# Linear-attention layer followed by a 2-of-4 sparse gated feed-forward block

A Trainium2 kernel in Tile, and a series of changes to it. Each change is traced through the code, then its result is given.

The kernel walks 16 steps, two head-group passes over eight 128-token chunks, and at each one projects q, k and v, attends four key/value groups with a running state, and applies the output projection. The projections and the feed-forward products use seven-product Strassen runs on TensorE, written as generators that, until attention ends, share the four `mm` slots of `ps_mm`. Queries and, except in the last step, attention outputs are transposed in 32 by 32 blocks on VectorE and finished by a store to DRAM and a rearranged load. Until attention ends, PE, Pool and SP keep the order in which the code issues their work, while ScalarE and most VectorE work is scheduled freely; data dependences and slot releases order the rest. The feed-forward part opens its first pools on the right side during step 14 and runs gate, up, 2-of-4 selection and down for four blocks of 512 tokens.

## The inputs

The reference program's inputs, by name, type and shape:

~~~text
L0_attn_x: float32 [2, 1024, 512]
L0_attn_Wq: float32 [2048, 512]
L0_attn_Wk: float32 [512, 512]
L0_attn_Wv: float32 [512, 512]
L0_attn_Wo: float32 [512, 2048]
L0_ffn_w_gate: float32 [512, 2048]
L0_ffn_w_up: float32 [512, 2048]
L0_ffn_w_down: float32 [2048, 512]
~~~

## The kernel

This version passes the check below.

~~~python
from contextlib import ExitStack
from functools import partial
import concourse.bass as bass
import concourse.tile as tile
from concourse import mybir
from concourse._compat import with_exitstack
from concourse.masks import make_identity
F32 = mybir.dt.float32
BF16 = mybir.dt.bfloat16
AF = mybir.ActivationFunctionType
ALU = mybir.AluOpType
PSUM = bass.MemoryType.PSUM
P = 128
B, S, DM = 2, 1024, 512
H, KVH, HD = 16, 4, 128
REP = H // KVH
DFF = 2048
NIC = DM // P
NC = S // P
NT = B * NC
NJB = DFF // 512
NM = NT // 4
LN_EPS = 1e-5
DEN_EPS = 1e-6
FACTORS = {1: (0, 0), 2: (1, 1), 3: (4, 2), 4: (2, 6), 5: (6, 3), 6: (3, 4), 7: (5, 5)}
@with_exitstack
def kernel_body(
    ctx: ExitStack,
    tc: tile.TileContext,
    x: bass.AP,
    wq: bass.AP,
    wk: bass.AP,
    wv: bass.AP,
    wo: bass.AP,
    w_gate: bass.AP,
    w_up: bass.AP,
    w_down: bass.AP,
    rope: bass.AP,
    out: bass.AP,
):
    nc = tc.nc
    const = ctx.enter_context(tc.tile_pool(name="const", bufs=1))
    small = ctx.enter_context(tc.tile_pool(name="small", bufs=3))
    dram = ctx.enter_context(tc.tile_pool(name="dram", bufs=1, space=bass.MemoryType.DRAM))
    eps = const.tile([P, 1], F32, name="eps")
    nc.gpsimd.memset(eps, LN_EPS)
    ident = const.tile([P, P], F32, name="ident")
    make_identity(nc, ident)
    causal = const.tile([P, P], F32, name="causal")
    nc.gpsimd.memset(causal, 1.0)
    nc.gpsimd.affine_select(
        out=causal,
        in_=causal,
        compare_op=ALU.is_ge,
        fill=0.0,
        base=0,
        pattern=[[1, P]],
        channel_multiplier=-1,
    )
    gu_dram = [
        [dram.tile([P, 7, 512], F32, name=f"gs{jb}"), dram.tile([P, 7, 512], F32, name=f"us{jb}")]
        for jb in range(NJB)
    ]
    d_dram = dram.tile([P, 7, NJB, 512], F32, name="d_dram")
    wkv_dram = dram.tile([P, 7, 2, 256], F32, name="wkv_dram")
    wq_dram = dram.tile([P, 7, 2, 512], F32, name="wq_dram")
    wo_dram = dram.tile([P, 7, 4, 256], F32, name="wo_dram")
    xf_dram = [dram.tile([P, 7, 2, P], F32, name=f"xf{c}") for c in range(NC)]
    qb_dram, ob_dram = (
        [[dram.tile([P, 4 * P], F32, name=f"{of}{k}{i}") for i in range(4)] for k in range(2)]
        for of in ("qb", "ob")
    )
    y_dram = [dram.tile([P, B, DM], F32, name=f"y{c}") for c in range(NC)]
    x2_dram = [dram.tile([P, B, DM], F32, name=f"x2_{c}") for c in range(NC)]
    def columns(w, j):
        return w[:, j * 512 : (j + 1) * 512].rearrange("(c p) o -> p c o", p=P)
    def layernorm_stats(src, tag):
        st = small.tile([P, 2, nc.vector.BN_STATS_DIM], F32, tag=f"st{tag}", name="st")
        nc.vector.bn_stats(st[:, 0, :], src)
        return st
    def layernorm_scale(src, tag, st=None):
        if st is None:
            st = layernorm_stats(src, tag)[:, 0:1, :]
        else:
            nc.vector.bn_stats(st[:, 1, :], src)
        mv = small.tile([P, nc.vector.BN_AGGR_DIM], F32, tag=f"mv{tag}", name="mv")
        nc.vector.bn_aggr(mv, st)
        rs = small.tile([P, 1], F32, tag=f"rs{tag}", name="rs")
        nc.scalar.activation(rs, mv[:, 1:2], AF.Sqrt, bias=eps)
        nc.vector.reciprocal(rs, rs)
        return mv[:, 0:1], rs
    def normalize(dst, src, mean, rs):
        nc.vector.tensor_scalar(dst, src, mean, rs, ALU.subtract, ALU.mult)
    def strassen(pools, shape, product, c11, c12, c22, done, split=False):
        psum, keeps = pools
        def bank(name):
            t = psum.tile([P, 512], F32, tag="mm", name=name)
            return t[:, 0 : shape[1] * shape[2]].rearrange("p (h d) -> p h d", d=shape[2])
        def keep(b, name):
            t = keeps.tile(shape, F32, tag="keep", name=name)
            nc.scalar.copy(t, b)
            return t
        b = bank("cb")
        product(b, 1, True)
        s1 = keep(b, "u1")
        yield
        a = bank("ca")
        product(a, 2, True)
        nc.vector.tensor_tensor(c11, s1, a, ALU.add)
        yield
        product(b, 6, False)
        s2 = keep(b, "u2")
        yield
        rows = range(shape[1]) if split else [slice(0, shape[1])]
        es = [bank("ce")[:, r] for r in rows]
        e = es if split else es[0]
        product(e, 5, True)
        yield
        product(b, 7, False)
        s3 = keep(b, "u3")
        for r, er in zip(rows, es):
            nc.vector.tensor_tensor(c22[:, r], s3[:, r], er, ALU.add)
        yield
        product(b, 4, False)
        done(b)
        yield
        product(e, 3, False)
        for r, er in zip(rows, es):
            nc.vector.tensor_tensor(c12[:, r], s2[:, r], er, ALU.add)
        yield
    def together(*runs):
        live = list(runs)
        while live:
            live = [r for r in live if next(r, live) is not live]
    pool = {}
    half = [P, 2, 256]
    def place(m, tt):
        return tt // 2, 2 * m + tt % 2
    def combinations(t, b11, b12, b21, b22, engine=None):
        nc.vector.tensor_tensor(t[:, 0], b12, b11, ALU.subtract)
        nc.vector.tensor_tensor(t[:, 1], b22, t[:, 0], ALU.subtract)
        nc.vector.tensor_tensor(t[:, 2], b21, t[:, 1], ALU.subtract)
        (engine or nc.gpsimd).tensor_tensor(b12, b22, b12, ALU.subtract)
        return [b11, b21, b22, t[:, 0], t[:, 1], b12, t[:, 2]]
    def load_x2(m):
        xts = []
        for c in range(2 * m, 2 * m + 2):
            t = pool["fx"].tile([P, B, DM], F32, tag="fx", name="fx")
            nc.sync.dma_start(out=t, in_=x2_dram[c])
            xts.append(t)
        return [xts[tt % 2][:, tt // 2, :] for tt in range(4)]
    def ffn_normalize(xts):
        xns = []
        for tt in range(4):
            mean, rs = layernorm_scale(xts[tt], "f")
            xn = pool["ln"].tile([P, NIC, P], F32, tag="ln", name="fxn")
            normalize(xn.rearrange("p c d -> p (c d)"), xts[tt], mean, rs)
            xns.append(xn)
        return xns
    def ffn_input(xns, psum, tag, engine=None):
        xnT = pool["xs"].tile([P, NIC, 4 * P], F32, tag="fxnT", name="fxnT")
        for tt in range(4):
            pt = psum.tile([P, NIC, P], F32, tag=tag, name="psx")
            for j in range(NIC):
                nc.tensor.transpose(pt[:, j, :], xns[tt][:, j, :], ident)
            nc.scalar.copy(xnT[:, :, tt * P : (tt + 1) * P], pt)
            yield
        t = pool["xs"].tile([P, 3, 2, 256], F32, tag="fxt", name="fxt")
        yield combinations(
            t,
            xnT[:, 0:2, 0:256],
            xnT[:, 0:2, 256:512],
            xnT[:, 2:4, 0:256],
            xnT[:, 2:4, 256:512],
            engine,
        )
    def load_gu(weights, i):
        w = pool["ring"].tile([P, 2, 2, P], F32, tag="gu", name="wgu")
        of = weights[:, FACTORS[i][0], :]
        nc.sync.dma_start(out=w.rearrange("p k j c -> p (k j c)"), in_=of)
        return w
    def project_ffn(load, xf):
        def product(bank, i, start):
            xi = FACTORS[i][1]
            w = load(i)
            for j in range(2):
                for k in range(2):
                    nc.tensor.matmul(
                        bank[:, j, :],
                        w[:, k, j, :],
                        xf[xi][:, k, :],
                        start=(start and j == 0 and k == 0),
                        stop=(j == 1 and k == 1),
                        skip_group_check=True,
                    )
        return product
    def gate(xf, jb, s, psum, load=None):
        def done(g21):
            nc.scalar.activation(s[:, 1::2, 0:256], g21, AF.Silu)
        yield from strassen(
            (psum, pool["keeps"]),
            half,
            project_ffn(load or partial(load_gu, gu_dram[jb][0]), xf),
            s[:, 0::2, 0:256],
            s[:, 0::2, 256:512],
            s[:, 1::2, 256:512],
            done,
        )
        nc.scalar.activation(s[:, 1::2, 256:512], s[:, 1::2, 256:512], AF.Silu)
        nc.scalar.activation(s[:, 0::2, :], s[:, 0::2, :], AF.Silu)
    def up(xf, jb, s, h, psum):
        def done(u21):
            nc.vector.tensor_tensor(h[:, 1::2, 0:256], s[:, 1::2, 0:256], u21, ALU.mult)
        yield from strassen(
            (psum, pool["keeps"]),
            half,
            project_ffn(partial(load_gu, gu_dram[jb][1]), xf),
            h[:, 0::2, 0:256],
            h[:, 0::2, 256:512],
            h[:, 1::2, 256:512],
            done,
        )
    def new_s(name):
        return pool["s"].tile([P, 4, 512], F32, tag="s", name=name)
    def hidden(xf, jb, s=None):
        h = pool["h"].tile([P, 4, 512], F32, tag="h", name="h")
        if s is None:
            s = new_s("s")
            together(gate(xf, jb, s, pool["ps"]), up(xf, jb, s, h, pool["ps"]))
        else:
            together(up(xf, jb, s, h, pool["ps"]))
        nc.vector.tensor_tensor(
            h[:, 1::2, 256:512], s[:, 1::2, 256:512], h[:, 1::2, 256:512], ALU.mult
        )
        nc.vector.tensor_tensor(h[:, 0::2, :], s[:, 0::2, :], h[:, 0::2, :], ALU.mult)
        a = new_s("a")
        for r in range(2):
            nc.scalar.activation(a[:, r::2, :], h[:, r::2, :], AF.Abs)
        g0 = pool["m"].tile([P, 3, 512], BF16, tag="g0", name="g0")
        nc.vector.tensor_tensor(
            g0, a[:, 0:1, :].broadcast_to([P, 3, 512]), a[:, 1:4, :], ALU.is_ge
        )
        g1 = pool["m"].tile([P, 2, 512], BF16, tag="g1", name="g1")
        nc.vector.tensor_tensor(
            g1, a[:, 1:2, :].broadcast_to([P, 2, 512]), a[:, 2:4, :], ALU.is_ge
        )
        g2 = pool["m"].tile([P, 512], BF16, tag="g2", name="g2")
        nc.vector.tensor_tensor(g2, a[:, 2, :], a[:, 3, :], ALU.is_ge)
        n = pool["m"].tile([P, 4, 512], BF16, tag="n", name="n")
        nc.vector.tensor_tensor(n[:, 0, :], g0[:, 0, :], g0[:, 1, :], ALU.add)
        nc.vector.tensor_tensor(n[:, 0, :], n[:, 0, :], g0[:, 2, :], ALU.add)
        nc.vector.tensor_tensor(n[:, 1, :], g1[:, 0, :], g0[:, 0, :], ALU.subtract)
        nc.vector.tensor_tensor(n[:, 1, :], n[:, 1, :], g1[:, 1, :], ALU.add)
        nc.vector.tensor_tensor(n[:, 2, :], g2, g0[:, 1, :], ALU.subtract)
        nc.vector.tensor_tensor(n[:, 2, :], n[:, 2, :], g1[:, 0, :], ALU.subtract)
        nc.vector.tensor_tensor(n[:, 3, :], g2, g1[:, 1, :], ALU.add)
        nc.vector.tensor_tensor(n[:, 3, :], n[:, 3, :], g0[:, 2, :], ALU.add)
        kept = ((2.0, ALU.is_ge), (1.0, ALU.is_ge), (0.0, ALU.is_ge), (1.0, ALU.is_le))
        for r, (count, op) in enumerate(kept):
            nc.vector.scalar_tensor_tensor(
                h[:, r, :], n[:, r, :], count, h[:, r, :], op, ALU.mult
            )
        t = pool["h"].tile([P, 3, 2, 256], F32, tag="ht", name="ht")
        return combinations(
            t, h[:, 0:2, 0:256], h[:, 0:2, 256:512], h[:, 2:4, 0:256], h[:, 2:4, 256:512]
        )
    def down(hf, last):
        def product(bank, i, start):
            wi, hi = FACTORS[i]
            w = pool["wd"].tile([P, NJB, 2, 256], F32, tag="wd", name="wd")
            nc.sync.dma_start(out=w.rearrange("p b k c -> p b (k c)"), in_=d_dram[:, wi])
            split = isinstance(bank, list)
            blocks = [(jb, j) for jb in range(NJB) for j in range(2)]
            if split:
                blocks.sort(key=lambda block: block[1])
            for jb, j in blocks:
                for k in range(2):
                    nc.tensor.matmul(
                        bank[j] if split else bank[:, j, :],
                        hf[jb][hi][:, k, j * P : (j + 1) * P],
                        w[:, jb, k, :],
                        start=(start and jb == 0 and k == 0 and (split or j == 0)),
                        stop=(jb == NJB - 1 and (split or j == 1) and k == 1),
                        skip_group_check=True,
                    )
        y = pool["y"].tile([P, 4, DM], F32, tag="y", name="y")
        together(
            strassen(
                (pool["ps"], pool["keeps"]),
                half,
                product,
                y[:, 0:2, 0:256],
                y[:, 2:4, 0:256],
                y[:, 2:4, 256:512],
                lambda t: nc.scalar.copy(y[:, 0:2, 256:512], t),
                last,
            )
        )
        return y
    def ffn_output(m, tt, xt_, y, last):
        b, c = place(m, tt)
        if last:
            mean, rs = layernorm_scale(y[:, 0:256], "y", layernorm_stats(y[:, 256:512], "y"))
        else:
            mean, rs = layernorm_scale(y, "y")
        yn = pool["ln"].tile([P, DM], F32, tag="ln", name="fyn")
        normalize(yn, y, mean, rs)
        (nc.vector if last else nc.gpsimd).tensor_tensor(yn, xt_, yn, ALU.add)
        nc.sync.dma_start(out=out[b, c * P : (c + 1) * P, :], in_=yn)
    STEPS = 2 * NC
    actx = ctx.enter_context(ExitStack())
    rctx = ctx.enter_context(ExitStack())
    def left(name, bufs, **more):
        return actx.enter_context(
            tc.tile_pool(name=name, bufs=bufs, reuse_waits="tile", **more)
        )
    def right(name, bufs):
        return rctx.enter_context(
            tc.tile_pool(name=name, bufs=bufs, side="right", reuse_waits="tile")
        )
    wo_pool = left("a_wo", 1)
    xp = left("a_x", 2)
    kv = left("a_kv", 2)
    qp = left("a_q", 2)
    ap_ = left("a_o", 1)
    stp = left("a_state", 2)
    ps_mm = left("ps_mm", 4, space=PSUM)
    ps_tr = left("ps_tr", 1, space=PSUM)
    ps_sc = left("ps_sc", 1, space=PSUM)
    ps_nm = left("ps_nm", 1, space=PSUM)
    wp = right("a_w", 1)
    prep = right("prep", 2)
    ln = right("a_ln", 2)
    rawp = right("a_raw", 2)
    def load_x(c):
        t = xp.tile([P, B, DM], F32, tag="x", name="x")
        nc.sync.dma_start(out=t, in_=x[:, c * P : (c + 1) * P, :].rearrange("b p d -> p b d"))
        return t
    def rows(w, first, blocks, col, width):
        return w[first * P : (first + blocks) * P, col : col + width].rearrange(
            "(k p) o -> p k o", p=P
        )
    def kv_quarter(gp, i, k):
        return rows((wk, wv)[i], 2 * k, 2, gp * 256, 256)
    def q_quarter(gp, i, k):
        return rows(wq, 2 * k, 2, (2 * gp + i) * 512, 512)
    def o_quarter(gp, i, k):
        return rows(wo, (2 * gp + k) * 4, 4, i * 256, 256)
    def new_factors(name, blocks, width):
        return (wo_pool if name == "wo" else wp).tile([P, 7, blocks, width], F32, tag=name, name=name)
    def sums(t, engine):
        a11, a12, a22, s2, s4, s3, s1 = (t[:, i] for i in range(7))
        for o, i0, i1, op in (
            (s1, s3, a22, ALU.add),
            (s2, s1, a11, ALU.subtract),
            (s3, a11, s3, ALU.subtract),
            (s4, a12, s2, ALU.subtract),
        ):
            engine.tensor_tensor(o, i0, i1, op)
            yield
    def load_quarters(t, quarter, engines):
        for n, (place, i, k) in enumerate(((0, 0, 0), (1, 0, 1), (5, 1, 0), (2, 1, 1))):
            engines[n % len(engines)].dma_start(out=t[:, place], in_=quarter(0, i, k))
    def load_rope(n):
        t = rawp.tile([P, 3, HD // 2], F32, tag="rope", name="rope")
        c = n % NC
        nc.sync.dma_start(out=t, in_=rope[c * P : (c + 1) * P])
        rope_sb[n] = t
    xt, rope_sb = {}, {}
    xt[0] = xp.tile([P, B, DM], F32, tag="x", name="x")
    for b, engine in enumerate((nc.sync, nc.scalar)):
        engine.dma_start(out=xt[0][:, b, :], in_=x[b, 0:P, :])
    wkv_sb = new_factors("wkv", 2, 256)
    load_quarters(wkv_sb, kv_quarter, (nc.scalar, nc.sync))
    wq_sb = new_factors("wq", 2, 512)
    load_quarters(wq_sb, q_quarter, (nc.sync, nc.scalar))
    load_rope(0)
    root = const.tile([P, 1], F32, name="root")
    nc.scalar.activation(root, eps, AF.Sqrt)
    wo_sb = new_factors("wo", 4, 256)
    weights = {0: (wkv_sb, wq_sb, wo_sb)}
    def prepare_load(src, view, dst):
        q = prep.tile([P, 4, 512], F32, tag="q", name="wraw")
        for to, of in src(q):
            nc.sync.dma_start(out=to, in_=of)
        return view(q), dst
    def prepare(units):
        loaded = prepare_load(*units[0])
        written = None
        yield
        for n in range(len(units)):
            (a11, a12, a21, a22), dst = loaded
            if written:
                written()
            for k, a in enumerate((a11, a12, a22)):
                nc.sync.dma_start(out=dst(k), in_=a)
            yield
            if n + 1 < len(units):
                loaded = prepare_load(*units[n + 1])
            nc.gpsimd.tensor_tensor(a22, a21, a22, ALU.add)
            nc.gpsimd.tensor_tensor(a21, a11, a21, ALU.subtract)
            yield
            nc.gpsimd.tensor_tensor(a11, a22, a11, ALU.subtract)
            nc.gpsimd.tensor_tensor(a12, a12, a11, ALU.subtract)
            def written(dst=dst, sums=(a11, a12, a21, a22)):
                for k, a in enumerate(sums):
                    nc.sync.dma_start(out=dst(3 + k), in_=a)
            yield
        written()
    def whole(of):
        return lambda q: [(q, of)]
    def quarters(quarter, part):
        def src(q):
            for n, (i, k) in enumerate(((0, 0), (0, 1), (1, 0), (1, 1))):
                of = quarter(1, i, k)[:, part]
                yield q[:, n, :].rearrange("p (k c) -> p k c", c=of.shape[2]), of
        return src
    def view_quarters(q):
        return [q[:, n, :] for n in range(4)]
    def view_gu(q):
        v = q.rearrange("p (h k) (j m c) -> p h k j m c", h=2, j=2, m=2)
        return [v[:, h, :, :, m, :] for m, h in ((0, 0), (0, 1), (1, 0), (1, 1))]
    def view_d(q):
        v = q.rearrange("p (h k) (m c) -> p h k m c", h=2, m=2)
        return [v[:, h, :, m, :] for m, h in ((0, 0), (0, 1), (1, 0), (1, 1))]
    def into_gu(t):
        return lambda n: t[:, n, :].rearrange("p (k j c) -> p k j c", k=2, j=2)
    def into_d(jb):
        return lambda n: d_dram[:, n, jb, :].rearrange("p (k c) -> p k c", k=2)
    def into_part(t, part):
        return lambda n: t[:, n, part]
    def part_of(t, part):
        return lambda n: t[:, n, part].rearrange("p k c -> p (k c)")
    def prepare_all():
        yield from sums(wo_sb, nc.gpsimd)
        units = []
        for quarter, t, parts in (
            (kv_quarter, wkv_dram, (slice(0, 2),)),
            (q_quarter, wq_dram, (slice(0, 1), slice(1, 2))),
            (o_quarter, wo_dram, (slice(0, 2), slice(2, 4))),
        ):
            for part in parts:
                units.append((quarters(quarter, part), view_quarters, part_of(t, part)))
        for jb in range(NJB):
            for i, w in enumerate((w_gate, w_up)):
                units.append((whole(columns(w, jb)), view_gu, into_gu(gu_dram[jb][i])))
        for jb in range(NJB):
            of = w_down[jb * 512 : (jb + 1) * 512, :].rearrange("(p r) o -> p r o", r=4)
            units.append((whole(of), view_d, into_d(jb)))
        yield from prepare(units)
    preparing = prepare_all()
    def transposed(src):
        t = ps_tr.tile([P, 4, P], F32, tag="tr", name="pst")
        for j in range(4):
            nc.tensor.transpose(t[:, j, :], src[:, j, :], ident)
        return t
    def turned(src):
        t = qp.tile([P, 4, 4, 32], F32, tag="blocks", name="blocks", bufs=4)
        nc.vector.transpose(
            out=t.rearrange("p b i r -> p i b r"),
            in_=src.rearrange("p i (b d) -> p i b d", d=32),
        )
        return t
    def store_blocks(t, to):
        nc.sync.dma_start(out=to, in_=t.rearrange("p b i r -> p (b i r)"))
    def load_blocks(t, of_):
        for b in range(4):
            nc.sync.dma_start(
                out=t[b * 32 : (b + 1) * 32],
                in_=of_.rearrange("(u d) (b e) -> b d u e", u=4, b=4)[b],
            )
    xf = {}
    def step_normalize(n):
        xns = []
        for b in range(B):
            mean, rs = layernorm_scale(xt[n][:, b, :], "a")
            normalize(xt[n][:, b, :], xt[n][:, b, :], mean, rs)
            xns.append(xt[n][:, b, :].rearrange("p (c d) -> p c d", c=NIC))
        return xns
    def step_input(n, xns, batches=range(B)):
        if 0 in batches:
            xf[n] = ln.tile([P, 7, 2, P], F32, tag="xf", name="xf")
        t = xf[n]
        for b in batches:
            pt = transposed(xns[b])
            if b == 0:
                nc.scalar.copy(t[:, 0:2].rearrange("p q k d -> p (q k) d"), pt)
            else:
                nc.vector.tensor_tensor(t[:, 3], pt[:, 0:2, :], t[:, 0], ALU.subtract)
                nc.scalar.copy(t[:, 2], pt[:, 2:4, :])
        if 1 in batches:
            nc.vector.tensor_tensor(t[:, 4], t[:, 2], t[:, 3], ALU.subtract)
            nc.vector.tensor_tensor(t[:, 5], t[:, 4], t[:, 0], ALU.subtract)
            nc.vector.tensor_tensor(t[:, 6], t[:, 1], t[:, 4], ALU.subtract)
            nc.sync.dma_start(out=xf_dram[n], in_=t)
    def step_input_again(n):
        t = ln.tile([P, 7, 2, P], F32, tag="xf", name="xf")
        nc.sync.dma_start(out=t, in_=xf_dram[n - NC])
        xf[n] = t
    def project(w, x_):
        def product(bank, i, start):
            wi, xi = FACTORS[i]
            for k in range(2):
                nc.tensor.matmul(
                    bank.rearrange("p h d -> p (h d)"),
                    x_[:, xi, k, :],
                    w[:, wi, k, :],
                    start=(start and k == 0),
                    stop=(k == 1),
                    skip_group_check=True,
                )
        return product
    def strassen_a(width, product, c11, c12, c22, done):
        return strassen((ps_mm, qp), [P, width // HD, HD], product, c11, c12, c22, done)
    def features(src, n, dst):
        half = HD // 2
        cos = rope_sb[n][:, 0, :].unsqueeze(1).broadcast_to([P, 8, half])
        sin = rope_sb[n][:, 1:3, :].unsqueeze(1).broadcast_to([P, 4, 2, half])
        u = rawp.tile([P, 4, HD], F32, tag="u", name="u")
        r = rawp.tile([P, 4, HD], F32, tag="r", name="r")
        nc.vector.tensor_tensor(
            u.rearrange("p h (t d) -> p (h t) d", t=2),
            src.rearrange("p h (t d) -> p (h t) d", t=2),
            cos,
            ALU.mult,
        )
        nc.vector.tensor_tensor(
            r.rearrange("p h (t d) -> p h t d", t=2),
            src.rearrange("p h (t d) -> p h t d", t=2)[:, :, ::-1, :],
            sin,
            ALU.mult,
        )
        nc.gpsimd.tensor_tensor(u, u, r, ALU.add)
        nc.scalar.activation(r, u, AF.Relu, scale=-1.0)
        nc.scalar.activation(r, r, AF.Exp, scale=-1.0)
        nc.vector.scalar_tensor_tensor(dst, u, 0.0, r, ALU.max, ALU.add)
    kf, kT, v1, q_blocks = {}, {}, {}, {}
    GROUPS = ((0, 0), (1, 1), (0, 1), (1, 0))
    def kv_products(n):
        raw = rawp.tile([P, 4, HD], F32, tag="raw", name="kraw", bufs=4)
        v = kv.tile([P, 4, HD + 1], F32, tag="v1", name="v1")
        nc.gpsimd.memset(v[:, :, HD : HD + 1], 1.0)
        v1[n] = v
        yield from strassen_a(
            256,
            project(weights[n // NC][0], xf[n]),
            raw[:, 0:2, :],
            raw[:, 2:4, :],
            v[:, 2:4, 0:HD],
            lambda t: nc.scalar.copy(v[:, 0:2, 0:HD], t),
        )
        f = kv.tile([P, 4, HD], F32, tag="kf", name="kf")
        features(raw, n, f)
        kf[n] = f
    def k_transposed(n):
        t = kv.tile([P, 4, P], F32, tag="kT", name="kT")
        nc.scalar.copy(t, transposed(kf[n]))
        kT[n] = t
    def q_products(n):
        raw = [rawp.tile([P, REP, HD], F32, tag="raw", name="qraw", bufs=4) for _ in range(3)]
        def feature(i, src):
            f = qp.tile([P, REP, HD], F32, tag="qf", name="qf", bufs=1)
            features(src, n, f)
            q_blocks[n, i] = turned(f)
        run = strassen_a(
            512,
            project(weights[n // NC][1], xf[n]),
            raw[0],
            raw[2],
            raw[1],
            lambda t: feature(2, t),
        )
        for i, _ in enumerate(run):
            if i == 1:
                feature(0, raw[0])
            elif i == 4:
                feature(1, raw[1])
            elif i == 6:
                feature(3, raw[2])
            yield
    state = {}
    qT, am, o, blocks = {}, {}, {}, {}
    def q_store(n, i):
        store_blocks(q_blocks.pop((n, i)), qb_dram[n % 2][i])
    def q_load(n, i):
        t = qp.tile([P, 4, P], F32, tag="qT", name="qT", bufs=4)
        load_blocks(t, qb_dram[n % 2][i])
        qT[n, i] = t
    def scores(n, i):
        b, j = GROUPS[i]
        sc = ps_sc.tile([P, 4, REP, 32], F32, tag="sc", name="sc")
        nc.tensor.matmul(
            sc.rearrange("p u h t -> p (u h t)"),
            kT[n][:, 2 * b + j, :],
            qT[n, i].rearrange("p u e -> p (u e)"),
            start=True,
            stop=True,
        )
        t = qp.tile([P, 4, REP, 32], F32, tag="am", name="am")
        mask = causal.rearrange("p (u t) -> p u t", t=32).unsqueeze(2)
        nc.vector.tensor_tensor(t, sc, mask.broadcast_to([P, 4, REP, 32]), ALU.mult)
        am[n, i] = t
    def attend(n, i):
        b, j = GROUPS[i]
        c = n % NC
        v = v1[n][:, 2 * b + j, :]
        nm = ps_nm.tile([P, 2, 512], F32, tag="nm", name="nm")
        nmv = nm[:, :, 0 : 2 * (HD + 1)].rearrange("p i (j d) -> p i j d", j=2)
        q, a = qT.pop((n, i)), am.pop((n, i)).rearrange("p u h t -> p u (h t)")
        for u in range(4):
            dst = nmv[:, u // 2, u % 2, :]
            if c > 0:
                nc.tensor.matmul(dst, q[:, u, :], state[b, j], start=True, stop=False)
            nc.tensor.matmul(dst, a[:, u, :], v, start=(c == 0), stop=True)
        if c < NC - 1:
            ds = nm[:, 0, 2 * (HD + 1) : 3 * (HD + 1)]
            nc.tensor.matmul(ds, kf[n][:, 2 * b + j, :], v, start=True, stop=True)
        den = small.tile([P, 2, 2], F32, tag="den", name="den")
        nc.vector.tensor_scalar_add(den, nmv[:, :, :, HD], DEN_EPS)
        nc.vector.reciprocal(den, den)
        t = qp.tile([P, 4, HD], F32, tag="o", name="o", bufs=1)
        nc.vector.tensor_tensor(
            t.rearrange("p (i j) d -> p i j d", i=2),
            nmv[:, :, :, 0:HD],
            den.unsqueeze(3).broadcast_to([P, 2, 2, HD]),
            ALU.mult,
        )
        if n + 1 < STEPS:
            blocks[n, i] = turned(t)
        else:
            o[n, i] = t
        if c < NC - 1:
            new = stp.tile([P, HD + 1], F32, tag=f"s{b}{j}", name="state")
            if c == 0:
                nc.scalar.copy(new, ds)
            else:
                nc.vector.tensor_tensor(new, ds, state[b, j], ALU.add)
            state[b, j] = new
    def heads(t):
        return t.rearrange("p (h d) -> p h d", d=HD)
    later, last = [], []
    of = {}
    def factor(n, place, bufs):
        t = ap_.tile([P, REP, P], F32, tag=f"of{place}", name="of", bufs=bufs)
        of[n, place] = t
        return t
    def o_store(n, i):
        store_blocks(blocks.pop((n, i)), ob_dram[n % 2][i])
    def o_factor(n, i):
        k = (0, 2, 1, 3)[i]
        return factor(n, k, 2 if k in (0, 2) else 1)
    def o_load(n, i):
        load_blocks(o_factor(n, i), ob_dram[n % 2][i])
    def o_transposed(n, i):
        t = transposed(o.pop((n, i))).rearrange("p u (h t) -> p h u t", t=32)
        nc.scalar.copy(o_factor(n, i).rearrange("p h (u t) -> p h u t", t=32), t)
    def o_sums(n):
        t1 = of[n, 3]
        t2, t3, t4 = (factor(n, 4 + k, 1) for k in range(3))
        nc.vector.tensor_tensor(t1, t1, of[n, 0], ALU.subtract)
        nc.vector.tensor_tensor(t2, of[n, 2], t1, ALU.subtract)
        t3_engine = nc.gpsimd if n + 1 < STEPS else nc.vector
        t3_engine.tensor_tensor(t3, t2, of[n, 0], ALU.subtract)
        nc.vector.tensor_tensor(t4, of[n, 1], t2, ALU.subtract)
    def o_products(n):
        gp, c = n // NC, n % NC
        w = weights[gp][2]
        def product(bank, i, start):
            wi, xi = FACTORS[i]
            for k in range(4):
                nc.tensor.matmul(
                    bank.rearrange("p h d -> p (h d)"),
                    of[n, xi][:, k, :],
                    w[:, wi, k, :],
                    start=(start and k == 0),
                    stop=(k == 3),
                    skip_group_check=True,
                )
        y = ap_.tile([P, B, DM], F32, tag="y", name="y", bufs=2)
        if gp == 1:
            part = ap_.tile([P, B, DM], F32, tag="part", name="ypart")
            nc.sync.dma_start(out=part, in_=y_dram[c])
            xr = load_x(c)
        yield from strassen_a(
            256,
            product,
            heads(y[:, 0, 0:256]),
            heads(y[:, 1, 0:256]),
            heads(y[:, 1, 256:512]),
            lambda t: nc.scalar.copy(heads(y[:, 0, 256:512]), t),
        )
        if gp == 0:
            later.append(lambda: nc.sync.dma_start(out=y_dram[c], in_=y))
            return
        for b in range(B):
            nc.gpsimd.tensor_tensor(y[:, b, :], y[:, b, :], part[:, b, :], ALU.add)
            mean, rs = layernorm_scale(y[:, b, :], "o")
            normalize(y[:, b, :], y[:, b, :], mean, rs)
        def residual():
            for b in range(B):
                nc.gpsimd.tensor_tensor(xr[:, b, :], xr[:, b, :], y[:, b, :], ALU.add)
            last.append(lambda: nc.sync.dma_start(out=x2_dram[c], in_=xr))
        later.append(residual)
    def load_pass(place, name, blocks, width, of_):
        t = new_factors(name, blocks, width)
        w = list(weights.get(1, (None,) * 3))
        w[place] = t
        weights[1] = tuple(w)
        for i in (1, 2, 6, 5, 7, 4, 3):
            f = FACTORS[i][0]
            nc.sync.dma_start(out=t[:, f], in_=of_[:, f])
            yield
    def run(g, times):
        for _ in range(times):
            next(g, None)
    def finish(g):
        for _ in g:
            pass
    def begin_ffn():
        for name, bufs in (("ring", 15), ("fx", 4), ("ln", 4), ("xs", 1), ("keeps", 4), ("s", 2)):
            pool[name] = ctx.enter_context(
                tc.tile_pool(name=f"f_{name}", bufs=bufs, side="right", reuse_waits="tile")
            )
        xts = load_x2(0)
        loaded = [
            {i: load_gu(gu_dram[jb][0], i) for i in (1, 2, 6, 5, 7, 4, 3)} for jb in range(2)
        ]
        return xts, loaded, ffn_normalize(xts)
    with tc.manual_schedule(
        engines={mybir.EngineType.PE, mybir.EngineType.Pool, mybir.EngineType.SP}
    ):
        with tc.manual_schedule(engines={mybir.EngineType.DVE}):
            xns = step_normalize(0)
            finish(sums(wkv_sb, nc.gpsimd))
            step_input(0, xns)
        xt[1] = load_x(1)
        load_rope(1)
        load_quarters(wo_sb, o_quarter, (nc.sync,))
        xt[2] = load_x(2)
        wq_sums = sums(wq_sb, nc.gpsimd)
        run(wq_sums, 2)
        finish(kv_products(0))
        finish(wq_sums)
        qpr = q_products(0)
        xns = step_normalize(1)
        run(qpr, 5)
        q_store(0, 0)
        step_input(1, xns)
        finish(qpr)
        k_transposed(0)
        q_store(0, 1)
        q_load(0, 0)
        q_store(0, 2)
        q_load(0, 1)
        q_store(0, 3)
        qpr = q_products(1)
        run(qpr, 5)
        q_load(0, 2)
        scores(0, 0)
        finish(qpr)
        opr = wo_loads = iter(())
        for n in range(STEPS):
            more = n + 1 < STEPS
            def first(i):
                if i == 1:
                    while later:
                        later.pop(0)()
                if i == 2:
                    while last:
                        last.pop(0)()
                if i > 0 and not more:
                    o_transposed(n, i - 1)
                if i == 2 and more:
                    q_store(n + 1, 3)
                if i > 0 and more:
                    o_store(n, i - 1)
                elif i == 0 and n > 0:
                    o_store(n - 1, 3)
                if i == 0:
                    q_load(n, 3)
                elif more:
                    q_load(n + 1, i - 1)
                if i > 0 and more:
                    o_load(n, i - 1)
                elif i == 0 and n > 0:
                    o_load(n - 1, 3)
                if i == 2 and n + 2 < STEPS:
                    load_rope(n + 2)
                next(preparing, None)
            def second(i):
                for k in ((0,), (1, 2), (), ())[i] if more else ():
                    q_store(n + 1, k)
                attend(n, i)
                if i < 3:
                    scores(n, i + 1)
                elif more:
                    scores(n + 1, 0)
            if not more:
                break
            if 0 < n and n + 2 < NC:
                xt[n + 2] = load_x(n + 2)
            if n > 0:
                qpr = q_products(n + 1)
            first(0)
            if n > 0:
                run(qpr, 2)
            if n + 2 < NC:
                xns = step_normalize(n + 2)
            if n > 0:
                run(qpr, 3)
            run(wo_loads, 2)
            second(0)
            opr = o_products(n - 1) if n > 0 else opr
            kvp = kv_products(n + 1)
            first(1)
            if n > 0:
                run(qpr, 1)
            run(kvp, 1)
            finish(qpr)
            wq_loads = wkv_loads = iter(())
            if n + 2 == NC:
                wq_loads = load_pass(1, "wq", 2, 512, wq_dram)
            run(kvp, 4)
            run(wq_loads, 2)
            run(wo_loads, 3)
            second(1)
            first(2)
            finish(kvp)
            if n + 2 == NC:
                wkv_loads = load_pass(0, "wkv", 2, 256, wkv_dram)
            if n > 0:
                o_sums(n - 1)
            if n + 2 < NC:
                step_input(n + 2, xns, [0])
            elif n + 2 < STEPS:
                step_input_again(n + 2)
            else:
                finish(preparing)
                rctx.close()
                xts, loaded, xns = begin_ffn()
                parts = ffn_input(xns, ps_mm, "mm", nc.vector)
            run(opr, 3)
            run(wq_loads, 2)
            run(wkv_loads, 3)
            second(2)
            first(3)
            run(wq_loads, 2)
            run(wkv_loads, 2)
            run(opr, 1)
            k_transposed(n + 1)
            run(opr, 1)
            if n + 2 < NC:
                step_input(n + 2, xns, [1])
            elif n + 2 == STEPS:
                run(parts, 1)
            run(wq_loads, 1)
            run(wkv_loads, 2)
            second(3)
            finish(opr)
            if n == NC:
                wo_loads = load_pass(2, "wo", 4, 256, wo_dram)
                run(wo_loads, 2)
        run(parts, 3)
        xf = next(parts)
        gates = [new_s("s") for _ in range(2)]
        early = [gate(xf, jb, gates[jb], ps_mm, loaded[jb].get) for jb in range(2)]
        first(0)
        second(0)
        run(early[0], 5)
        opr = o_products(n - 1)
        first(1)
        second(1)
        finish(early[0])
        first(2)
        o_sums(n - 1)
        run(opr, 5)
        second(2)
        finish(opr)
        first(3)
        run(early[1], 2)
        second(3)
        run(early[1], 3)
        o_transposed(n, 3)
        o_sums(n)
        finish(early[1])
        finish(o_products(n))
        while later or last:
            (later or last).pop(0)()
    actx.close()
    def late(name, bufs, **more):
        pool[name] = ctx.enter_context(
            tc.tile_pool(name=f"f_{name}", bufs=bufs, reuse_waits="tile", **more)
        )
    late("wd", 3)
    late("h", 4)
    late("m", 1)
    late("y", 1)
    late("ps", 8, space=PSUM)
    for m in range(NM):
        hf = [hidden(xf, jb, gates.pop(0) if gates else None) for jb in range(NJB)]
        if m + 1 < NM:
            xts_next = load_x2(m + 1)
            *_, xf = ffn_input(ffn_normalize(xts_next), pool["ps"], "mm")
        end = m + 1 == NM
        y = down(hf, end)
        for tt in range(4):
            ffn_output(m, tt, xts[tt], y[:, tt, :], end and tt >= 2)
        if m + 1 < NM:
            xts = xts_next
def kernel(**inputs):
    import numpy as _np
    import concourse.bacc as _bacc
    import concourse.tile as _tile
    from concourse import mybir as _mybir
    from concourse.bass_utils import run_bass_kernel_spmd as _run
    given = {name: _np.asarray(a) for name, a in inputs.items()}
    def grouped(w):
        return w.reshape(DM, NJB, P, 4).transpose(0, 1, 3, 2).reshape(DM, DFF)
    inv_freq = _np.float32(1.0) / _np.float32(10000.0) ** (
        _np.arange(0, HD, 2, dtype=_np.float32) / _np.float32(HD)
    )
    freqs = _np.outer(_np.arange(S, dtype=_np.float32), inv_freq)
    cos, sin = _np.cos(freqs), _np.sin(freqs)
    laid_out = {
        "x": given["L0_attn_x"],
        "wq": given["L0_attn_Wq"].T,
        "wk": given["L0_attn_Wk"].T,
        "wv": given["L0_attn_Wv"].T,
        "wo": given["L0_attn_Wo"].T,
        "w_gate": grouped(given["L0_ffn_w_gate"]),
        "w_up": grouped(given["L0_ffn_w_up"]),
        "w_down": given["L0_ffn_w_down"],
        "rope": _np.stack([cos, -sin, sin], axis=1),
    }
    nc = _bacc.Bacc("TRN2", target_bir_lowering=False, num_devices=1)
    arrays, args = {}, []
    for name, a in laid_out.items():
        a = _np.ascontiguousarray(a)
        arrays[f"in_{name}_dram"] = a
        args.append(
            nc.dram_tensor(
                f"in_{name}_dram", a.shape, _mybir.dt.from_np(a.dtype), kind="ExternalInput"
            ).ap()
        )
    args.append(
        nc.dram_tensor("out_0_dram", (B, S, DM), _mybir.dt.float32, kind="ExternalOutput").ap()
    )
    with _tile.TileContext(nc) as tc:
        kernel_body(tc, *args)
    r = _run(nc, [arrays], core_ids=[0])
    return r.results[0]["out_0_dram"]
~~~

## The check

Each version is built for the chip and then run in the instruction-level simulator with its race detector on. The run must end, and the outputs must be finite and agree with the reference within bounds. A version can fail by a data race (a PSUM bank conflict among them), a semaphore race, a deadlock, NaN or inf, wrong values, a read of memory that it has not written, or a refusal by the build. The simulator fills memory that was never written with NaN and refuses most reads of bytes that still belong to an earlier tile. Tile gives a tile its slot at its first write; tiles of one tag take their slots in the order in which the code first writes them, while other ready work may be reordered; a deadlock over slots is found when the kernel is built.

## Change 1, to the kernel above

~~~diff
--- before.py
+++ after.py
@@ -606,25 +606,26 @@
         v = v1[n][:, 2 * b + j, :]
         nm = ps_nm.tile([P, 2, 512], F32, tag="nm", name="nm")
         nmv = nm[:, :, 0 : 2 * (HD + 1)].rearrange("p i (j d) -> p i j d", j=2)
-        q, a = qT.pop((n, i)), am.pop((n, i)).rearrange("p u h t -> p u (h t)")
-        for u in range(4):
-            dst = nmv[:, u // 2, u % 2, :]
+        q, a = qT.pop((n, i)), am.pop((n, i))
+        for h in range(REP):
+            dst = nmv[:, h // 2, h % 2, :]
             if c > 0:
-                nc.tensor.matmul(dst, q[:, u, :], state[b, j], start=True, stop=False)
-            nc.tensor.matmul(dst, a[:, u, :], v, start=(c == 0), stop=True)
+                nc.tensor.matmul(dst, q[:, h, :], state[b, j], start=True, stop=False)
+            nc.tensor.matmul(dst, a[:, h, :], v, start=(c == 0), stop=True)
         if c < NC - 1:
             ds = nm[:, 0, 2 * (HD + 1) : 3 * (HD + 1)]
             nc.tensor.matmul(ds, kf[n][:, 2 * b + j, :], v, start=True, stop=True)
         den = small.tile([P, 2, 2], F32, tag="den", name="den")
         nc.vector.tensor_scalar_add(den, nmv[:, :, :, HD], DEN_EPS)
         nc.vector.reciprocal(den, den)
-        t = qp.tile([P, 4, HD], F32, tag="o", name="o", bufs=1)
-        nc.vector.tensor_tensor(
-            t.rearrange("p (i j) d -> p i j d", i=2),
-            nmv[:, :, :, 0:HD],
-            den.unsqueeze(3).broadcast_to([P, 2, 2, HD]),
-            ALU.mult,
-        )
+        t = qp.tile([P, REP, HD], F32, tag="o", name="o", bufs=1)
+        for h in range(REP):
+            nc.scalar.activation(
+                t[:, h, :],
+                nmv[:, h // 2, h % 2, 0:HD],
+                AF.Copy,
+                scale=den[:, h // 2, h % 2 : h % 2 + 1],
+            )
         if n + 1 < STEPS:
             blocks[n, i] = turned(t)
         else:
~~~

It makes `attend` loop over `h`, slicing `am` unflattened, and divides by the denominator in four `nc.scalar.activation` calls instead of one vector multiply. Two things are to be checked: whether `a[:, h, :]` and `q[:, h, :]` select the same 128 query columns for every `h`, and whether each `den[:, h // 2, h % 2 : h % 2 + 1]` scales the rows whose denominator it holds.

`load_blocks` fills `qT` as `[P, 4, P]`, with the 32-token block `u` on the second axis and head by token inside each 128-column run. `scores` multiplies it flattened and writes `am` as `[P, 4, REP, 32]`, so both tiles share one column order. `a[:, h, :]` indexes the `u` axis and leaves 4 runs of 32 that lie back to back, columns `128*h` to `128*h + 127`. `q[:, h, :]` is the same range. The loop name says head but the value is a token block, and both matmuls add into one `dst`.

`v` ends in a ones column and `state` carries its sum, so column `HD` of `nmv[:, h // 2, h % 2, :]` is the denominator of each row. `den` has the same two indices, and its slice is one value per partition. The Trainium skill, page "ScalarE: Activation LUTs", says an ACTIVATE multiplies by a per-partition scale before its function. Each row gets its own reciprocal, and four calls fill all of `t` before `turned` or `transposed` reads it.

Verdict: it passes the check.

Result: the version passed the check.

## Change 2, on top of change 1

~~~diff
--- before.py
+++ after.py
@@ -455,20 +455,24 @@
             nc.tensor.transpose(t[:, j, :], src[:, j, :], ident)
         return t
     def turned(src):
-        t = qp.tile([P, 4, 4, 32], F32, tag="blocks", name="blocks", bufs=4)
+        t = qp.tile([P, 4, REP, 32], F32, tag="blocks", name="blocks", bufs=4)
         nc.vector.transpose(
-            out=t.rearrange("p b i r -> p i b r"),
-            in_=src.rearrange("p i (b d) -> p i b d", d=32),
+            out=t.rearrange("p b h t -> p h b t"),
+            in_=src.rearrange("p h (b d) -> p h b d", d=32),
         )
         return t
     def store_blocks(t, to):
-        nc.sync.dma_start(out=to, in_=t.rearrange("p b i r -> p (b i r)"))
-    def load_blocks(t, of_):
+        nc.sync.dma_start(out=to, in_=t.rearrange("p b h t -> p (b h t)"))
+    def load_blocks(of_):
+        t = qp.tile([P, 4, REP, 32], F32, tag="landed", name="landed")
         for b in range(4):
             nc.sync.dma_start(
-                out=t[b * 32 : (b + 1) * 32],
+                out=t[b * 32 : (b + 1) * 32].rearrange("d u h t -> d u (h t)"),
                 in_=of_.rearrange("(u d) (b e) -> b d u e", u=4, b=4)[b],
             )
+        return t.rearrange("p u h t -> p h u t")
+    def by_block(t):
+        return t.rearrange("p h (u t) -> p h u t", t=32)
     xf = {}
     def step_normalize(n):
         xns = []
@@ -579,26 +583,29 @@
                 feature(3, raw[2])
             yield
     state = {}
-    qT, am, o, blocks = {}, {}, {}, {}
+    qT, am, o, blocks, landed = {}, {}, {}, {}, {}
     def q_store(n, i):
         store_blocks(q_blocks.pop((n, i)), qb_dram[n % 2][i])
     def q_load(n, i):
-        t = qp.tile([P, 4, P], F32, tag="qT", name="qT", bufs=4)
-        load_blocks(t, qb_dram[n % 2][i])
+        landed["q", n, i] = load_blocks(qb_dram[n % 2][i])
+    def q_copy(n, i):
+        t = qp.tile([P, REP, P], F32, tag="qT", name="qT", bufs=3)
+        nc.scalar.copy(by_block(t), landed.pop(("q", n, i)))
         qT[n, i] = t
     def scores(n, i):
         b, j = GROUPS[i]
-        sc = ps_sc.tile([P, 4, REP, 32], F32, tag="sc", name="sc")
+        sc = ps_sc.tile([P, REP, P], F32, tag="sc", name="sc")
         nc.tensor.matmul(
-            sc.rearrange("p u h t -> p (u h t)"),
+            sc.rearrange("p h t -> p (h t)"),
             kT[n][:, 2 * b + j, :],
-            qT[n, i].rearrange("p u e -> p (u e)"),
+            qT[n, i].rearrange("p h t -> p (h t)"),
             start=True,
             stop=True,
         )
-        t = qp.tile([P, 4, REP, 32], F32, tag="am", name="am")
-        mask = causal.rearrange("p (u t) -> p u t", t=32).unsqueeze(2)
-        nc.vector.tensor_tensor(t, sc, mask.broadcast_to([P, 4, REP, 32]), ALU.mult)
+        t = qp.tile([P, REP, P], F32, tag="am", name="am")
+        nc.vector.tensor_tensor(
+            t, sc, causal.unsqueeze(1).broadcast_to([P, REP, P]), ALU.mult
+        )
         am[n, i] = t
     def attend(n, i):
         b, j = GROUPS[i]
@@ -647,22 +654,25 @@
         return t
     def o_store(n, i):
         store_blocks(blocks.pop((n, i)), ob_dram[n % 2][i])
-    def o_factor(n, i):
-        k = (0, 2, 1, 3)[i]
-        return factor(n, k, 2 if k in (0, 2) else 1)
     def o_load(n, i):
-        load_blocks(o_factor(n, i), ob_dram[n % 2][i])
-    def o_transposed(n, i):
-        t = transposed(o.pop((n, i))).rearrange("p u (h t) -> p h u t", t=32)
-        nc.scalar.copy(o_factor(n, i).rearrange("p h (u t) -> p h u t", t=32), t)
+        landed["o", n, i] = load_blocks(ob_dram[n % 2][i])
+    def o_copy(n, i, t=None):
+        t = landed.pop(("o", n, i)) if t is None else t
+        if i < 3:
+            place = (0, 2, 1)[i]
+            nc.scalar.copy(by_block(factor(n, place, 1 if place == 1 else 2)), t)
+        else:
+            nc.vector.tensor_tensor(
+                by_block(factor(n, 3, 1)), t, by_block(of[n, 0]), ALU.subtract
+            )
     def o_sums(n):
-        t1 = of[n, 3]
         t2, t3, t4 = (factor(n, 4 + k, 1) for k in range(3))
-        nc.vector.tensor_tensor(t1, t1, of[n, 0], ALU.subtract)
-        nc.vector.tensor_tensor(t2, of[n, 2], t1, ALU.subtract)
+        nc.vector.tensor_tensor(t2, of[n, 2], of[n, 3], ALU.subtract)
         t3_engine = nc.gpsimd if n + 1 < STEPS else nc.vector
         t3_engine.tensor_tensor(t3, t2, of[n, 0], ALU.subtract)
         nc.vector.tensor_tensor(t4, of[n, 1], t2, ALU.subtract)
+    def o_transposed(n, i):
+        o_copy(n, i, by_block(transposed(o.pop((n, i)))))
     def o_products(n):
         gp, c = n // NC, n % NC
         w = weights[gp][2]
@@ -755,9 +765,11 @@
         q_load(0, 1)
         q_store(0, 3)
         qpr = q_products(1)
-        run(qpr, 5)
+        run(qpr, 4)
+        q_copy(0, 0)
         q_load(0, 2)
         scores(0, 0)
+        q_copy(0, 1)
         finish(qpr)
         opr = wo_loads = iter(())
         for n in range(STEPS):
@@ -769,8 +781,16 @@
                 if i == 2:
                     while last:
                         last.pop(0)()
+                if i < 2:
+                    q_copy(n, i + 2)
+                elif more:
+                    q_copy(n + 1, i - 2)
                 if i > 0 and not more:
                     o_transposed(n, i - 1)
+                if i < 2 and n > 0:
+                    o_copy(n - 1, i + 2)
+                elif i > 1 and more:
+                    o_copy(n, i - 2)
                 if i == 2 and more:
                     q_store(n + 1, 3)
                 if i > 0 and more:
@@ -808,20 +828,17 @@
             if n + 2 < NC:
                 xns = step_normalize(n + 2)
             if n > 0:
-                run(qpr, 3)
+                run(qpr, 2)
             run(wo_loads, 2)
             second(0)
             opr = o_products(n - 1) if n > 0 else opr
-            kvp = kv_products(n + 1)
             first(1)
-            if n > 0:
-                run(qpr, 1)
-            run(kvp, 1)
             finish(qpr)
             wq_loads = wkv_loads = iter(())
             if n + 2 == NC:
                 wq_loads = load_pass(1, "wq", 2, 512, wq_dram)
-            run(kvp, 4)
+            kvp = kv_products(n + 1)
+            run(kvp, 3)
             run(wq_loads, 2)
             run(wo_loads, 3)
             second(1)
@@ -840,7 +857,7 @@
                 rctx.close()
                 xts, loaded, xns = begin_ffn()
                 parts = ffn_input(xns, ps_mm, "mm", nc.vector)
-            run(opr, 3)
+            run(opr, 2)
             run(wq_loads, 2)
             run(wkv_loads, 3)
             second(2)
~~~

It lands transposed blocks in `landed` tiles, copies them head-major into `qT` and the output factors, and shifts several products in the schedule. Two things are to be checked: whether each `landed` slot is released by a copy that can run before the load reusing it must complete, and whether the copied column order agrees with `causal`, `attend` and `o_products`.

`landed` takes the default of `qp`, two slots. The prologue loads (0, 0) and (0, 1), then `q_copy(0, 0)` comes before `q_load(0, 2)`. Each `first(i)` issues its `q_copy` and `o_copy` before its `q_load` and `o_load`, so at most two landings are unread. Query tile `4n+i+2` takes the `qT` slot of `4n+i-1`, which `second(i-1)` or the previous `second(3)` has attended. Factors 0 and 2 have two slots; factors 1 and 3 are written in the next step's `first(0)` and `first(1)`, and for step 15 in `first(3)` and after `second(3)`, each time after `finish(opr)`. No copy waits for a later load. Each product run ends before the next begins, so two `mm` tiles serve, and three beside `psx`.

A landing holds `u`, `h`, `t`, and its returned view is `p h u t`. `by_block` splits 128 as `(u t)`, so `qT[:, h, 32*u + t]` is one token of one head, under its own column of `causal`. `attend` then has 128 tokens as rows and `h` as slice.

`turned` and the second landing repeat that order, giving factors of feature, head, token. `o_products` reads `of[n, xi][:, k, :]` per head. Factor 3 is still block minus `of[n, 0]`.

Verdict: it passes the check.

Result: the version passed the check.

## Change 3, on top of change 2

~~~diff
--- before.py
+++ after.py
@@ -728,7 +728,7 @@
         for _ in g:
             pass
     def begin_ffn():
-        for name, bufs in (("ring", 15), ("fx", 4), ("ln", 4), ("xs", 1), ("keeps", 4), ("s", 2)):
+        for name, bufs in (("ring", 16), ("fx", 4), ("ln", 4), ("xs", 1), ("keeps", 4), ("s", 2)):
             pool[name] = ctx.enter_context(
                 tc.tile_pool(name=f"f_{name}", bufs=bufs, side="right", reuse_waits="tile")
             )
@@ -866,11 +866,12 @@
             run(wkv_loads, 2)
             run(opr, 1)
             k_transposed(n + 1)
-            run(opr, 1)
+            run(opr, 2)
             if n + 2 < NC:
                 step_input(n + 2, xns, [1])
             elif n + 2 == STEPS:
                 run(parts, 1)
+            run(opr, 1)
             run(wq_loads, 1)
             run(wkv_loads, 2)
             second(3)
@@ -884,20 +885,19 @@
         early = [gate(xf, jb, gates[jb], ps_mm, loaded[jb].get) for jb in range(2)]
         first(0)
         second(0)
-        run(early[0], 5)
+        run(early[0], 4)
         opr = o_products(n - 1)
         first(1)
+        finish(early[0])
         second(1)
-        finish(early[0])
         first(2)
         o_sums(n - 1)
-        run(opr, 5)
+        run(opr, 4)
         second(2)
+        first(3)
         finish(opr)
-        first(3)
-        run(early[1], 2)
         second(3)
-        run(early[1], 3)
+        run(early[1], 4)
         o_transposed(n, 3)
         o_sums(n)
         finish(early[1])
~~~

It enlarges the `ring` pool from 15 to 16 buffers and moves steps of `opr` and `early` late in each step and in the tail. Two things are to be checked: whether the pools opened by `begin_ffn` fit in SBUF beside the attention pools still open, and whether `of[n - 1, 1]` has had its last read before `first(3)` writes its single slot again.

`begin_ffn` runs at `n = 14`, after `rctx.close()` but with every `left` pool open. With tiles rounded up to 32 bytes per partition, `a_wo` takes 28,672 bytes, `a_x` 8,192, `a_kv` 12,352, `a_q` 30,720, `a_o` 30,720 and `a_state` 4,352; `const` and `small` take at least 2,336. That is 117,344.

On the right, 16 `ring` tiles of 2,048 make 32,768, then `fx` takes 16,384, `ln` 8,192, `xs` 14,336 and `keeps` 8,192, together 79,872. The Trainium skill, page "SBUF — State Buffer", gives about 208 KiB usable per partition, 212,992 bytes. At most 15,776 remain when the last pool, `s`, asks for two tiles of `[P, 4, 512]`, 16,384 bytes. The sixteenth `ring` buffer has taken the 2,048 bytes it needed.

`run(opr, 4)` issues products 1, 2, 6 and 5, and `FACTORS[2]` is `(1, 1)`, so `of[n - 1, 1]` is read before `first(3)`. The order is sound, but pool `f_s` cannot be placed.

Verdict: the build refuses it.

Result: the version was refused by the build.

~~~text
ValueError: Not enough space for pool "f_s" with 16 kb per partition, max_allocated=0 in MemoryType.SB. There was 14.875 kb per partition left
  Pool allocated at kernel.py:732
  line 967, in kernel: kernel_body(tc, *args)
~~~

## Change 4, on top of change 2

~~~diff
--- before.py
+++ after.py
@@ -866,11 +866,12 @@
             run(wkv_loads, 2)
             run(opr, 1)
             k_transposed(n + 1)
-            run(opr, 1)
+            run(opr, 2)
             if n + 2 < NC:
                 step_input(n + 2, xns, [1])
             elif n + 2 == STEPS:
                 run(parts, 1)
+            run(opr, 1)
             run(wq_loads, 1)
             run(wkv_loads, 2)
             second(3)
@@ -884,20 +885,19 @@
         early = [gate(xf, jb, gates[jb], ps_mm, loaded[jb].get) for jb in range(2)]
         first(0)
         second(0)
-        run(early[0], 5)
+        run(early[0], 4)
         opr = o_products(n - 1)
         first(1)
+        finish(early[0])
         second(1)
-        finish(early[0])
         first(2)
         o_sums(n - 1)
-        run(opr, 5)
+        run(opr, 4)
         second(2)
+        first(3)
         finish(opr)
-        first(3)
-        run(early[1], 2)
         second(3)
-        run(early[1], 3)
+        run(early[1], 4)
         o_transposed(n, 3)
         o_sums(n)
         finish(early[1])
~~~

It moves steps of `opr` and `early` relative to `step_input`, `parts`, `first` and `second` late in each step and in the tail. Two things are to be checked: whether the `mm` tiles live at each point of the new order fit in the four `ps_mm` slots, and whether `o_products(n - 1)` has finished with each single-buffered output factor before `o_transposed` or `o_sums` claims its slot.

`strassen` yields after products 1, 2, 6, 5, 7, 4 and 3. Bank `b` lives through steps 1 to 6, `a` only in step 2 and `e` from 4 to 7, so one run holds at most two `mm` tiles. In the loop `opr` starts after `finish(kvp)` and takes 2, 1, 2 and 1 steps, then `finish(opr)` takes the last. At `n = 14`, `run(parts, 1)` adds one `psx` to `b` and `e`: three of four slots. In the tail `early[0]` is finished before `opr` starts, `opr` before `early[1]`, and `early[1]` before `o_products(n)`, so two suffice.

The products read factors 0, 1, 4, 3, 5, 6, 2 in turn. `run(opr, 4)` covers the first four, so factor 1 has had its last read on PE when `first(3)` calls `o_transposed(n, 2)`, which writes factor 1. `finish(opr)` reads 5, 6 and 2. Only afterwards do `o_transposed(n, 3)` claim factor 3 and `o_sums(n)` claim 4, 5 and 6. Each slot is released by work issued earlier.

Verdict: it passes the check.

Result: the version passed the check.

## Change 5, to the kernel above

~~~diff
--- before.py
+++ after.py
@@ -588,17 +588,18 @@
         qT[n, i] = t
     def scores(n, i):
         b, j = GROUPS[i]
-        sc = ps_sc.tile([P, 4, REP, 32], F32, tag="sc", name="sc")
+        sc = ps_sc.tile([P, REP, P], F32, tag="sc", name="sc")
         nc.tensor.matmul(
-            sc.rearrange("p u h t -> p (u h t)"),
+            sc.rearrange("p h t -> p (h t)"),
             kT[n][:, 2 * b + j, :],
-            qT[n, i].rearrange("p u e -> p (u e)"),
+            qT[n, i].rearrange("p h t -> p (h t)"),
             start=True,
             stop=True,
         )
-        t = qp.tile([P, 4, REP, 32], F32, tag="am", name="am")
-        mask = causal.rearrange("p (u t) -> p u t", t=32).unsqueeze(2)
-        nc.vector.tensor_tensor(t, sc, mask.broadcast_to([P, 4, REP, 32]), ALU.mult)
+        t = qp.tile([P, REP, P], F32, tag="am", name="am")
+        nc.vector.tensor_tensor(
+            t, sc, causal.unsqueeze(1).broadcast_to([P, REP, P]), ALU.mult
+        )
         am[n, i] = t
     def attend(n, i):
         b, j = GROUPS[i]
@@ -606,12 +607,12 @@
         v = v1[n][:, 2 * b + j, :]
         nm = ps_nm.tile([P, 2, 512], F32, tag="nm", name="nm")
         nmv = nm[:, :, 0 : 2 * (HD + 1)].rearrange("p i (j d) -> p i j d", j=2)
-        q, a = qT.pop((n, i)), am.pop((n, i)).rearrange("p u h t -> p u (h t)")
-        for u in range(4):
-            dst = nmv[:, u // 2, u % 2, :]
+        q, a = qT.pop((n, i)), am.pop((n, i))
+        for h in range(REP):
+            dst = nmv[:, h // 2, h % 2, :]
             if c > 0:
-                nc.tensor.matmul(dst, q[:, u, :], state[b, j], start=True, stop=False)
-            nc.tensor.matmul(dst, a[:, u, :], v, start=(c == 0), stop=True)
+                nc.tensor.matmul(dst, q[:, h, :], state[b, j], start=True, stop=False)
+            nc.tensor.matmul(dst, a[:, h, :], v, start=(c == 0), stop=True)
         if c < NC - 1:
             ds = nm[:, 0, 2 * (HD + 1) : 3 * (HD + 1)]
             nc.tensor.matmul(ds, kf[n][:, 2 * b + j, :], v, start=True, stop=True)
~~~

It reshapes `sc` and `am` to `[P, REP, P]`, applies `causal` once per index of the second axis, and loops over `h` in `attend`. Two things are to be checked: whether `q[:, h, :]` and `a[:, h, :]` cover the same queries, and whether the column order that `load_blocks` gives `qT` puts each query under its own column of the broadcast `causal`.

`qT` is `[P, 4, P]` and `am` is now `[P, REP, P]`, both with 128 columns per index. `scores` flattens `qT` without moving anything, so `q[:, h, :]` and `a[:, h, :]` are the same flat columns `128*h` to `128*h + 127`. They cover the same queries, and the two matmuls into `dst` agree.

`turned` stores head by 32 tokens inside each block, and `load_blocks` puts partition block `u` on the second axis. Flat column `128*u + 32*head + t` of `qT` is therefore token `32*u + t` of that head. The new product lays `causal` over the last axis, so this query meets mask column `32*head + t`. `causal` is 1 where column is at least row, so the query keeps keys up to `32*head + t`, not `32*u + t`.

The two agree only where `head` equals `u`. Token 64 of head 0 keeps key 0 alone of its chunk where 65 are due; token 0 of head 3 takes keys 0 to 96, of which 96 lie in its future. Key 0 always survives, so no denominator is empty, but each sums the same wrong set as its numerator, and the outputs are wrong.

Verdict: it gives wrong values.

Result: the version gave wrong values.

~~~text
output 0 (2, 1024, 512): relative error 3.563e-01 (under 2e-2 is asked for); farthest at (0, 96, 29): 0.2286996841430664 for -5.758639335632324
~~~

## Change 6, on top of change 2

~~~diff
--- before.py
+++ after.py
@@ -375,8 +375,6 @@
     wq_sb = new_factors("wq", 2, 512)
     load_quarters(wq_sb, q_quarter, (nc.sync, nc.scalar))
     load_rope(0)
-    root = const.tile([P, 1], F32, name="root")
-    nc.scalar.activation(root, eps, AF.Sqrt)
     wo_sb = new_factors("wo", 4, 256)
     weights = {0: (wkv_sb, wq_sb, wo_sb)}
     def prepare_load(src, view, dst):
@@ -866,11 +864,12 @@
             run(wkv_loads, 2)
             run(opr, 1)
             k_transposed(n + 1)
-            run(opr, 1)
+            run(opr, 2)
             if n + 2 < NC:
                 step_input(n + 2, xns, [1])
             elif n + 2 == STEPS:
                 run(parts, 1)
+            run(opr, 1)
             run(wq_loads, 1)
             run(wkv_loads, 2)
             second(3)
@@ -884,20 +883,19 @@
         early = [gate(xf, jb, gates[jb], ps_mm, loaded[jb].get) for jb in range(2)]
         first(0)
         second(0)
-        run(early[0], 5)
+        run(early[0], 4)
         opr = o_products(n - 1)
         first(1)
+        finish(early[0])
         second(1)
-        finish(early[0])
         first(2)
         o_sums(n - 1)
-        run(opr, 5)
+        run(opr, 4)
         second(2)
+        first(3)
         finish(opr)
-        first(3)
-        run(early[1], 2)
         second(3)
-        run(early[1], 3)
+        run(early[1], 4)
         o_transposed(n, 3)
         o_sums(n)
         finish(early[1])
~~~

It removes the `root` tile with its early Sqrt activation and moves steps of `opr` and `early` late in each step and in the tail. Two things are to be checked: whether `AF.Sqrt` in `layernorm_scale` stays correct without the earlier activation, and whether `o_products(n - 1)` has read `of[n - 1, 1]` for the last time before `first(3)` writes the next tile of that tag.

`root` was a `const` tile written by one activation and read by no line. `layernorm_scale` takes `mv[:, 1:2]` from `bn_aggr` and `bias=eps`, and `eps` is still set by `nc.gpsimd.memset(eps, LN_EPS)`; both are tracked dependences of the `AF.Sqrt`. The build puts a table load before every activation that needs one, as it must where `AF.Exp` and `AF.Sqrt` alternate. Each Sqrt has its inputs and its table, and the value of `rs` does not depend on `root`.

In the tail `n` is 15 and `o_sums(n - 1)` reads `of[14, 1]` for its last difference. `run(opr, 4)` then issues products 1, 2, 6 and 5, and `FACTORS[2]` is `(1, 1)`, the one product that takes factor 1. `second(2)` follows, then `first(3)`, whose `o_transposed(n, 2)` reaches `o_copy` with place 1 and one buffer. The three products left for `finish(opr)` read factors 5, 6 and 2. For its slot the copy into `of[15, 1]` waits only for reads already issued, so the slot passes on without a circle. Each product run still ends before the next begins, so with one `psx` at most three of the four `mm` slots are live.

Verdict: it passes the check.

Result: the version passed the check.

## Change 7, to the kernel above

~~~diff
--- before.py
+++ after.py
@@ -848,11 +848,12 @@
             run(wkv_loads, 2)
             run(opr, 1)
             k_transposed(n + 1)
-            run(opr, 1)
+            run(opr, 2)
             if n + 2 < NC:
                 step_input(n + 2, xns, [1])
             elif n + 2 == STEPS:
                 run(parts, 1)
+            run(opr, 1)
             run(wq_loads, 1)
             run(wkv_loads, 2)
             second(3)
@@ -866,20 +867,19 @@
         early = [gate(xf, jb, gates[jb], ps_mm, loaded[jb].get) for jb in range(2)]
         first(0)
         second(0)
-        run(early[0], 5)
+        run(early[0], 4)
         opr = o_products(n - 1)
         first(1)
+        finish(early[0])
         second(1)
-        finish(early[0])
         first(2)
         o_sums(n - 1)
-        run(opr, 5)
+        run(opr, 4)
         second(2)
+        first(3)
         finish(opr)
-        first(3)
-        run(early[1], 2)
         second(3)
-        run(early[1], 3)
+        run(early[1], 4)
         o_transposed(n, 3)
         o_sums(n)
         finish(early[1])
~~~

It moves steps of `opr` and `early` relative to `step_input`, `parts`, `first` and `second`, leaving the operations themselves unchanged. Two things are to be checked: whether the single-buffered factor that `o_transposed(n, 2)` writes in `first(3)` is free while `o_products(n - 1)` is unfinished, and whether `opr`, `parts` and `early` never need more than four live `mm` tiles in `ps_mm`.

`o_factor(n, 2)` picks place 1, which has one buffer. Its earlier tile, `of[14, 1]`, is read by `o_sums(n - 1)` and by product 2, since `FACTORS[2]` is `(1, 1)`. Both stand before `first(3)`: `run(opr, 4)` issues products 1, 2, 6 and 5. `finish(opr)` then reads factors 5, 6 and 2 only, and factor 2 has two slots. `o_transposed(n, 3)` and `o_sums(n)`, which claim factors 3 to 6, follow `finish(opr)`. No write waits for a read issued after it.

One `strassen` run holds at most two `mm` tiles: `b` in steps 1 to 6, beside `a` in step 2 or `e` from step 4. In the loop `opr` takes 3, 1, 2 and 1 steps, all seven, and `finish(opr)` runs only the code after them. At `n = 14`, `run(parts, 1)` adds one `psx` to `e` and, until its last copy has run, `b`: at most three of four. In the tail `early[0]` ends before `opr` starts, `opr` before `early[1]`, and `early[1]` before `o_products(n)`, so two slots serve.

Verdict: it passes the check.

Result: the version passed the check.
